# A change to a kernel

A Trainium2 kernel in raw Bass. Each change is traced through the code before it is run; then its result is given, and at the end why.

## The inputs

From the reference program:

~~~python
kernel_name = 'mk_adaln_ffn_d2_seqx_r8_3b3c16'
~~~

The reference program's inputs, by name, type and shape:

~~~text
x: float32 [32, 32, 256]
itok_B_0_7: int32 [32]
L0_cond_weights: float32 [8, 32, 32]
L0_ffn_Wr: float32 [8, 256]
L0_ffn_Wg: float32 [8, 176, 256]
L0_ffn_Wu: float32 [8, 176, 256]
L0_ffn_Wd: float32 [8, 256, 176]
L1_cond_Wg: float32 [256, 1024]
L1_cond_Wu: float32 [256, 1024]
L1_cond_Wd: float32 [1024, 256]
L1_cond_Ag: float32 [8, 256, 16]
L1_cond_Bg: float32 [8, 16, 1024]
L1_cond_Au: float32 [8, 256, 16]
L1_cond_Bu: float32 [8, 16, 1024]
L1_cond_Ad: float32 [8, 1024, 16]
L1_cond_Bd: float32 [8, 16, 256]
L1_ffn_router_w: float32 [16, 256]
L1_ffn_w_gate: float32 [16, 256, 176]
L1_ffn_w_up: float32 [16, 256, 176]
L1_ffn_w_down: float32 [16, 176, 256]
L1_ffn_sh_gate: float32 [256, 704]
L1_ffn_sh_up: float32 [256, 704]
L1_ffn_sh_down: float32 [704, 256]
L1_ffn_sh_gate_w: float32 [256, 1]
~~~

## The kernel

This version passes the check below. Parts that the changes do not touch are left out, as marked.

~~~python
from contextlib import ExitStack
import numpy as np
import concourse.bass as bass
from concourse import mybir
F32 = mybir.dt.float32
F32R = mybir.dt.float32r
BF16 = mybir.dt.bfloat16
I32 = mybir.dt.int32
U32 = mybir.dt.uint32
ALU = mybir.AluOpType
ACT = mybir.ActivationFunctionType
AX_X = mybir.AxisListType.X
P = 128
H = 256
KH = H // P
B, S = 32, 32
N = B * S
NT = N // P
HALF = N // 2
# ... lines 20 to 24 left out
CAP = max(1, int(1.25 * (N * 2 / E0)))
E1, K1 = 16, 4
# ... lines 27 to 29 left out
L0, COND, SH = 0, 1, 2
STAGES = (L0, COND, SH)
NC = {L0: E0 * I_EXP // P, COND: I_COND // P, SH: -(-I_SH // P)}
C0 = {st: sum(NC[o] for o in STAGES if o < st) for st in STAGES}
SLOT_TILES = N * K1 // P + E1 - 1
RING = 4
XG = 16
AHEAD = XG + 2
HALF_I = I_EXP // 2
GU_N = 2 * I_EXP
SLOT_COLS = SLOT_TILES + SLOT_TILES % 2
# ... lines 41 to 46 stand in the diff
WMAX = max(WIDTH.values())
SH_TAIL = I_SH - (NC[SH] - 1) * P
assert 2 * SH_TAIL == P
SM_A = 0
SM_BD = SM_A + KH * 2 * P
SM_SPLIT = SM_BD + H
SM_R0 = 0
SM_R1 = SM_R0 + KH * E0
R_N = SM_R1 + KH * LOGIT1
WD_CUT = -(-K1 * NT * (SLOT_COLS + ROUTE_N) // (4 * H))
WD_EXPERTS = ((WD_CUT, E1), (0, WD_CUT))
X_TOK_AT = 6 * 2 * H
CS_ID, CS_TRI, CS_N = 0, P, 2 * P
CB_F, CB_HI, CB_LO, CB_N = 0, E0, 2 * E0, 3 * E0
# ... lines 61 to 67 left out
CT_DUMP = CT_TOK + NT * K1
CT_P1 = CT_DUMP + SLOT_TILES
# ... lines 70 to 74 left out
def build(nc, d):
    with ExitStack() as ctx:
        def sb(name, shape, dt=F32):
            return ctx.enter_context(nc.sbuf_tensor(name, shape, dt))
        def sem(name):
            return ctx.enter_context(nc.semaphore(name))
        cst = sb("cst", [P, CS_N])
# ... lines 82 to 91 left out
        w1_lo = sb("w1_lo", [P, E1 * GU_N], F32R)
        w1_gu1 = sb("w1_gu1", [P, E1 * GU_N])
        oh_val_store = sb_under("oh_val_store", [P, K1 * NT * (SLOT_COLS + ROUTE_N)], BF16)
        lora_store = sb_under("lora_store", [P, E1 * 2 * H], F32R)
        w1_dn = sb("w1_dn", [P, E1 * 2 * H])
        def carve(store, sizes):
            at, parts_of = 0, []
            for n in sizes:
                parts_of.append(store[:, at:at + n])
# ... lines 101 to 113 left out
        w1_hi = sb("w1_hi", [P, E1 * GU_N], F32R)
# ... lines 115 to 130 left out
        r_w = sb("r_w", [P, NT, K1])
# ... lines 132 to 138 left out
        r_oh = sb("r_oh", [P, K1, NT, E1])
        r_ohb = sb("r_ohb", [P, K0, NT, E0], BF16)
        r_kept = sb("r_kept", [P, K1, NT, E1])
# ... lines 142 to 152 left out
        slot_k = sb("slot_k", [P, K1, NT])
        slot_i = sb("slot_i", [P, K1, NT], I32)
        place_i = sb("place_i", [P, 2, K1, NT], I32)
        place = sb("place", [P, 2, K1, NT], BF16)
        row_e = sb("row_e", [P, P, NT], BF16)
        tile_e = sb("tile_e", [P, SLOT_COLS, NT], BF16)
        planes = sb("planes", [P, K1, NT], BF16)
        got = sb("got", [P, SLOT_TILES])
        own_f = sb("own_f", [1, SLOT_TILES])
        own = sb("own", [1, SLOT_TILES], I32)
        empty = sb("empty", [P, SLOT_TILES])
        get_i = sb("get_i", [P, SLOT_TILES], I32)
        get = sb("get", [P, SLOT_TILES], I32)
        put = sb("put", [P, SLOT_TILES], U32)
        w_raw = [sb(f"w_raw{i}", [P, WMAX]) for i in range(2)]
        w_hi = [sb(f"w_hi{i}", [P, WMAX], F32R) for i in range(2)]
        w_lo = [sb(f"w_lo{i}", [P, WMAX], F32R) for i in range(2)]
        silu = [sb(f"silu{i}", [P, HALF]) for i in range(2)]
        hid = [sb(f"hid{i}", [P, HALF]) for i in range(2)]
        hid_hi = [sb(f"hid_hi{i}", [P, HALF], F32R) for i in range(2)]
        hid_lo = [sb(f"hid_lo{i}", [P, HALF], F32R) for i in range(2)]
        oh_row = oh_row_store[:].rearrange("p (r k t) -> p r k t", k=K1, t=NT)
        oh_tile, oh_val = carve(oh_val_store, [K1 * NT * SLOT_COLS, K1 * NT * ROUTE_N])
        oh_tile = oh_tile.rearrange("p (c k t) -> p c k t", k=K1, t=NT)
        oh_val = oh_val.rearrange("p (j c k t) -> p j c k t", j=2, k=K1, t=NT)
        wide = slice(WIDTH[SH], WIDTH[SH] + H)
        xg = carve(sb("xg", [P, 2 * H]), [H] * 2) + [w[i][:, wide] for w in (w_raw, w_hi, w_lo) for i in range(2)]
        xg += [wsel[:].rearrange("p t d -> p (t d)"), wsub[:].rearrange("p s d -> p (s d)"), r_cmp[:].rearrange("p e f -> p (e f)")]
        xg += carve(r_oh[:].rearrange("p k t e -> p (k t e)"), [H] * 2) + carve(r_kept[:].rearrange("p k t e -> p (k t e)"), [H] * 2)
        xg = [v.bitcast(F32) for v in xg] + [row_e[:, 0:P // 2].rearrange("p r t -> p (r t)").bitcast(F32)]
        xgT_hi = [sb(f"xgT_hi{i}", [P, P], F32R) for i in range(2)]
        xgT_lo = [sb(f"xgT_lo{i}", [P, P], F32R) for i in range(2)]
        xgT_1 = [sb(f"xgT_1{i}", [P, P]) for i in range(2)]
# ... lines 186 to 198 stand in the diff
            return ctx.enter_context(nc.psum_tensor(name, [P, 512], F32))
        Y = [[bank(f"y{m}{s}") for s in range(2)] for m in range(KH)]
        GU = [[bank(f"gu{s}{j}") for j in range(2)] for s in range(2)]
        HA = GU[1]
        logit_ps, rank_ps, combT_ps = GU[1][0], Y[0][1], Y[1]
        ROUTE, turn_ps = GU[1]
        at = np.cumsum([0, NT * LOGIT1, NT * E1, E1, ROUTE_N])
        logit1_ps, rank1_ps, count_ps, slot_ps = (ROUTE[:, a:b] for a, b in zip(at[:-1].tolist(), at[1:].tolist()))
        xgT_ps = [GU[1][1][:, i * H:(i + 1) * H] for i in range(2)]
        gu_ps = [GU[0][i][:, 0:GU_N] for i in range(2)]
        hidT_ps = [GU[1][0][0:HALF_I, i * H:(i + 1) * H] for i in range(2)]
        out_ps = [Y[0][i][:, 0:H] for i in range(2)]
        s_in = {k: sem("in_" + k) for k in ("cst", "idx", "small", "wsub", "xtok0", "xtok1", "xT", "cst0", "cst1", "routers", "idx_t", "sel")}
        s_raw = [sem(f"raw_landed{i}") for i in range(2)]
# ... lines 213 to 227 left out
        t_dn, t_put = sem("tile_down"), sem("tile_out_ready")
        s_y = [sem(f"choice_rows_written{j}") for j in range(RING)]
        s_fin, s_fadd = [sem(f"choices_landed{t}") for t in range(NT)], [sem(f"choices_added{t}") for t in range(NT)]
        s_out = sem("out_written")
        s_whi, s_whd = sem("w_hi_ready"), sem("w_hi_down_ready")
        s_wg, s_w = sem("w_gate_up_split"), sem("w_split")
        s_small = sem("small_split")
        s_g, s_u, s_d = sem("gate_done"), sem("up_done"), sem("down_done")
        s_silu, s_prod, s_h = sem("silu_done"), sem("prod_done"), sem("hid_done")
        s_hh, s_hl = sem("hid_hi_done"), sem("hid_lo_done")
        s_chain = sem("dve_chain")
        s_soh, s_ws8 = sem("subjects_ready"), sem("half_selected")
        s_blk, s_xc = sem("wblk_ready"), sem("cond0_done")
        s_x1 = sem("x1_ready")
        s_actf, s_acth, s_actl = sem("act_f_ready"), sem("act_hi_ready"), sem("act_lo_ready")
        s_cb16 = sem("consts_ready")
        s_logit, s_lgc, s_rlg, s_exp = sem("logits_done"), sem("logits_read"), sem("shifted_ready"), sem("exp_done")
        s_oh, s_rank = sem("onehot_ready"), sem("rank_done")
        s_cmb, s_cmbT, s_cmbS = sem("comb_ready"), sem("combT_done"), sem("combT_split_in_sbuf")
# ... lines 247 to 255 stand in the diff
            first, last = c * P // I_EXP, ((c + 1) * P - 1) // I_EXP
            cut = P // 2 if first == last else last * I_EXP - c * P
            return ((first, 0, cut), (last, cut, P))
        def pair(st, n, s):
            return GU[s if st == L0 or isinstance(n, int) and n == 2 * C0[COND] + 1 else 0]
        def run_tiles(eng, step):
            body = (SLOT_TILES - 2 * RING - 2) // RING
            for i in range(RING):
                step(i, i)
            with eng.Fori(0, body) as r:
                for j in range(RING):
                    step(RING + j + RING * r, j)
            for i in range(RING + RING * body, SLOT_TILES):
                step(i, i % RING)
        def gu_cols(st):
            return slice(0, 2 * KIN[st] * P)
        def split_cols(q):
            return slice(q * SPLIT_EXP * GU_N, (q + 1) * SPLIT_EXP * GU_N)
        def dn_cols(st):
            return slice(2 * KIN[st] * P, WIDTH[st])
        def select_subject(eng, t):
# ... lines 277 to 282 stand in the diff
            return bass.ds(i, 1)
        def isa(i, lo):
            return not isinstance(i, int) or i >= lo
        def below(i, hi):
            return not isinstance(i, int) or i < hi
        def run_chunks(eng, st, first, last, chunk):
            pairs = (last - first) // 2
            if pairs > 1:
                with eng.Fori(0, pairs) as i:
                    for k in range(2):
                        chunk(C0[st] + first + k + 2 * i, (C0[st] + first + k) % 2)
                first += 2 * pairs
            for c in range(first, last):
                chunk(C0[st] + c, (C0[st] + c) % 2)
        def wait_pos(eng, s, v):
            if not isinstance(v, int) or v > 0:
                eng.wait_ge(s, v)
        @block.sync
        def _(sp):
            sp.dma_start(idx_ti[:], d["idx_t"]).then_inc(s_in["idx_t"], 16)
            sp.dma_start(cst0[:], d["cst0"]).then_inc(s_in["cst0"], 16)
            sp.dma_start(wsub[:], d["wsub"]).then_inc(s_in["wsub"], 16)
            sp.dma_start(x_tok[:, 0:NT // 2], d["x_tok"][:, 0:NT // 2]).then_inc(s_in["xtok0"], 16)
            sp.dma_start(x_tok[:, NT // 2:], d["x_tok"][:, NT // 2:]).then_inc(s_in["xtok1"], 16)
            def raw(st, c, par):
                wait_pos(sp, s_w, c - 1)
                sp.dma_start(w_raw[par][:, 0:WIDTH[st]], d["w"][st][bass.ds(c - C0[st], 1)]
                             .rearrange("a p n -> (a p) n")).then_inc(s_raw[par], 16)
            def raw_first(st):
                for c in range(C0[st], C0[st] + 2):
                    raw(st, c, c % 2)
            def combs(st, c, par):
                wait_pos(sp, s_h, 2 * c - 2)
                for e, a, b in comb_rows(c):
                    sp.dma_start(comb_b[par][a:b], d["scr"][e:e + 1, :].unsqueeze(1).broadcast_to([1, b - a, N])
                                 ).then_inc(s_comb[par], 16)
            raw_first(L0)
            sp.dma_start(idx_i[:], d["idx"].broadcast_to([P, B])).then_inc(s_in["idx"], 16)
            sp.dma_start(cst[:], d["cst"]).then_inc(s_in["cst"], 16)
            sp.dma_start(routers[:], d["routers"]).then_inc(s_in["routers"], 16)
            sp.dma_start(sel_raw[0:CB_N], d["sel"]).then_inc(s_in["sel"], 16)
            sp.dma_start(small, d["small"]).then_inc(s_in["small"], 16)
            for c in range(2, 4):
                raw(L0, c, c % 2)
            sp.dma_start(xT[:], d["xT"]).then_inc(s_in["xT"], 16)
            sp.wait_ge(s_cmbF, 2)
            sp.dma_start(d["scr"], combT[0:E0, :]).then_inc(s_scr, 16)
            sp.wait_ge(s_scr, 16)
            def l0_chunk(c, par):
                combs(L0, c, par)
                raw(L0, c + 2, par)
# ... lines 334 to 337 left out
            sp.dma_start(cst1[:], d["cst1"]).then_inc(s_in["cst1"], 16)
            raw_first(COND)
            sp.wait_ge(s_h, 2 * NC[L0])
            def w1_piece(k):
                n = W1_EXP * GU_N
                sp.dma_start(w1_raw[:, k * n:(k + 1) * n], d["w1_gu"][:, k * n:(k + 1) * n]).then_inc(s_w1[k], 16)
                at = E1 * GU_N + k * n
                sp.dma_start(w1_gu1[:, k * n:(k + 1) * n], d["w1_gu"][:, at:at + n]).then_inc(s_w1g, 16)
            def cond_chunk(c, par):
                raw(COND, c, par)
                w1_piece(c - C0[COND])
            for k in range(2):
                w1_piece(k)
            for c in range(C0[COND] + 2, C0[COND] + NC[COND]):
                cond_chunk(c, c % 2)
            raw_first(SH)
            for c in range(C0[SH] + 2, C0[SH] + 4):
                raw(SH, c, c % 2)
            sp.wait_ge(s_x2c, 4)
            sp.dma_start(d["x2"].rearrange("(t p) h -> p t h", p=P), x_tok[:]).then_inc(s_x2, 16)
            raw(SH, C0[SH] + 4, C0[SH] % 2)
            sp.wait_ge(s_bd, 2)
            sp.wait_ge(s_x2, 16)
            def w1_dn_piece(k):
                w = slice(*(e * 2 * H for e in WD_EXPERTS[k]))
                sp.dma_start(w1_dn[0:HALF_I, w], d["w1_dn"][:, w]).then_inc(s_w1d, 16)
            w1_dn_piece(0)
            sp.wait_ge(s_slot, 2)
            w1_dn_piece(1)
            raw(SH, C0[SH] + 5, (C0[SH] + 5) % 2)
            for j in range(RING):
                sp.wait_ge(s_y[j], 16 * len(range(j, SLOT_TILES, RING)))
            for t in range(NT):
# ... lines 371 to 377 stand in the diff
        def _(pool):
            pool.wait_ge(s_in["wsub"], 16)
            pool.wait_ge(s_soh, 1)
            select_subject(nc.gpsimd, slice(NT // 2, NT)).then_inc(s_ws8, 1)
            def low(st, c, par):
                for rounded, split, w in ((s_whi, s_wg, gu_cols(st)), (s_whd, s_w, dn_cols(st))):
                    pool.wait_ge(rounded, c + 1)
                    nc.gpsimd.tensor_tensor(w_lo[par][:, w], w_raw[par][:, w], w_hi[par][:, w].bitcast(F32),
                                            ALU.subtract).then_inc(split, 1)
# ... lines 387 to 391 left out
            nc.gpsimd.tensor_tensor(small_lo[:], small, small_hi[:].bitcast(F32),
                                    ALU.subtract).then_inc(s_small, 1)
            run_chunks(pool, L0, 2, NC[L0], lambda c, par: low(L0, c, par))
            def w1_low(q):
                pool.wait_ge(s_w1h, q + 1)
                w = split_cols(q)
                nc.gpsimd.tensor_tensor(w1_lo[:, w], w1_raw[:, w], w1_hi[:, w].bitcast(F32),
                                        ALU.subtract).then_inc(s_w1l, 1)
            for k in range(NC[COND]):
                low(COND, C0[COND] + k, (C0[COND] + k) % 2)
                if k:
                    w1_low(k - 1)
            low(SH, C0[SH], C0[SH] % 2)
            w1_low(NC[COND] - 1)
            for k in range(1, 3):
                low(SH, C0[SH] + k, (C0[SH] + k) % 2)
# ... lines 408 to 412 left out
            def scatter(i, j):
                pool.wait_ge(t_put, i + 1)
                nc.gpsimd.indirect_dma_start(d["y_k"], bass.IndirectOffsetOnAxis(ap=put[:, i:i + 1], axis=0), t_out[j], None
                                             ).then_inc(s_y[j], 16)
            def step(i, j):
                scatter(i, j)
                if i < SLOT_TILES - AHEAD:
# ... lines 420 to 424 left out
            for i in range(SLOT_TILES):
                step(i, i % RING)
        @block.scalar
        def _(act):
            A = nc.scalar
            def round_gate_up(st, c, par):
                act.wait_ge(s_raw[par], 8 * (c - par) + 16)
                wait_pos(act, s_d if st == COND else s_u, 2 * c - 2)
                w = gu_cols(st)
                A.activation(w_hi[par][:, w], w_raw[par][:, w], ACT.Copy).then_inc(s_whi, 1)
            def round_down(st, c, par):
                wait_pos(act, s_d, 2 * c - 2)
                w = dn_cols(st)
                A.activation(w_hi[par][:, w], w_raw[par][:, w], ACT.Copy).then_inc(s_whd, 1)
# ... lines 439 to 441 left out
            def silu_of(st, n, s, tail=False):
                act.wait_ge(*((s_u, n + 1) if tail else (s_g, n + 1)))
                wait_pos(act, s_prod, n - 1)
                gate = pair(st, n, s)[s if tail else 0][0:SH_TAIL if tail else P]
                A.activation(silu[s][rows(tail)], gate, ACT.Silu).then_inc(s_silu, 1)
            def hid_high(st, n, s, tail=False):
                if st == L0:
                    act.wait_ge(s_h, n + 1)
                else:
                    act.wait_ge(s_prod, n + 1)
                wait_pos(act, s_d, n - 1)
                A.activation(hid_hi[s][rows(tail)], hid[s][rows(tail)], ACT.Copy).then_inc(s_hh, 1)
# ... lines 454 to 467 left out
            for s in range(2):
                act.wait_ge(s_xc, s + 1)
                for m in range(KH):
                    A.activation(act_f[:, m, half(s)], Y[m][s][:], ACT.Copy).then_inc(s_actf, 1)
            for s in range(2):
                for m in range(KH):
                    act.wait_ge(s_actf, s * KH + m + 1)
                    A.activation(act_hi[:, m, half(s)], act_f[:, m, half(s)], ACT.Copy).then_inc(s_acth, 1)
            act.wait_ge(s_rlg, 1)
            A.activation(r_ex[:, :, 0:E0], r_lg[:, :, 0:E0], ACT.Exp).then_inc(s_exp, 1)
            for n in range(4):
                silu_of(L0, n, n % 2)
                if n == 1:
                    for s in range(2):
                        act.wait_ge(s_cmbS, s + 1)
                        A.activation(combT[0:E0, half(s)], combT_ps[s][0:E0, :], ACT.Copy).then_inc(s_cmbF, 1)
                if n == 2:
                    round_gate_up(L0, 2, 0)
            for c in range(SPREAD):
                for s in range(2):
                    act.wait_ge(s_sprd, 2 * c + s + 1)
                    A.activation(comb_b[c][:, half(s)], Y[c][s][:], ACT.Copy).then_inc(s_sprS, 1)
# ... lines 490 to 493 left out
            for s in range(2):
                for m in range(KH):
                    act.wait_ge(s_x1, s * KH + m + 1)
                    A.activation(act_hi[:, m, half(s)], xT[:, m, half(s)], ACT.Copy).then_inc(s_acth, 1)
            for s in range(2):
                for j in range(2):
                    act.wait_ge(s_lam, 2 * s + j + 1)
                    A.activation(la_hi[:, j, half(s)], la[:, j, half(s)], ACT.Copy).then_inc(s_lah, 1)
            def w1_high(q):
                act.wait_ge(s_w1[q], 16)
                w = split_cols(q)
                A.activation(w1_hi[:, w], w1_raw[:, w], ACT.Copy).then_inc(s_w1h, 1)
            for k in range(NC[COND]):
                c = C0[COND] + k
                chunk_of(COND, SH if k == NC[COND] - 1 else None)(c, c % 2)
                w1_high(k)
            for s in range(2):
                act.wait_ge(s_lam, 4 + s + 1)
                A.activation(la_hi[:, 0, half(s)], la[:, 0, half(s)], ACT.Copy).then_inc(s_lah, 1)
            for s in range(2):
                act.wait_ge(s_bd, s + 1)
                for m in range(KH):
                    A.activation(act_f[:, m, half(s)], Y[m][s][:], ACT.Copy).then_inc(s_actf, 1)
            c = C0[SH]
            def turned(b):
                act.wait_ge(s_x2t, b + 1)
                A.activation(x_tok[:, 2 * b:2 * b + 2].rearrange("p t h -> p (t h)"), turn_ps[:],
                             ACT.Copy).then_inc(s_x2c, 1)
            def turned_in(i, par):
# ... lines 523 to 525 left out
                A.activation(xgT_hi[par][:], xgT_ps[par][:, 0:P], ACT.Copy).then_inc(t_xh, 1)
                A.activation(xgT_1[par][:], xgT_ps[par][:, P:2 * P], ACT.Copy).then_inc(t_xTs, 1)
            def shared(k, s, behind_silu=None):
                silu_of(SH, 2 * (c + k) + s, s)
                if behind_silu:
                    behind_silu()
                hid_high(SH, 2 * (c + k) + s, s)
            def gate_spread(s):
                act.wait_ge(s_sgp, s + 1)
                A.activation(sg_b[:, half(s)], turn_ps[:], ACT.Copy).then_inc(s_sgb, 1)
            def sized(f, k):
                f(SH, c + k, (c + k) % 2)
            sized(round_weights, 1)
            shared(0, 0, lambda: turned(0))
            act.wait_ge(s_rlg, 2)
            A.activation(r_ex[:], r_lg[:], ACT.Exp).then_inc(s_exp, 1)
            shared(0, 1, lambda: turned(1))
            sized(round_gate_up, 2)
            turned(2)
            shared(1, 0, lambda: turned(3))
            sized(round_down, 2)
            shared(1, 1)
            sized(round_gate_up, 3)
            gate_spread(0)
            shared(2, 0)
            sized(round_down, 3)
            gate_spread(1)
# ... lines 553 to 561 stand in the diff
                if isa(i, 2):
                    act.wait_ge(t_hd, i - 1)
# ... lines 564 to 577 stand in the diff
                s, n, tail = u % 2, 2 * (c + NA) + u, u >= 2
                if tail:
                    act.wait_ge(s_u, n + 1)
                else:
# ... lines 582 to 589 stand in the diff
            def chain(ins):
                count[0] += 1
                ins.then_inc(s_chain, 1)
                dve.wait_ge(s_chain, count[0])
            V = nc.vector
            blkm = cst0[:, CI_BLK:CI_BLK + BG]
            dve.wait_ge(s_in["idx_t"], 16)
            chain(V.tensor_copy(idx_t[:], idx_ti[:]))
            dve.wait_ge(s_in["cst0"], 16)
# ... lines 599 to 602 left out
            for q in range(4):
                t = slice(q * NT // 4, (q + 1) * NT // 4)
# ... lines 605 to 615 left out
            dve.wait_ge(s_in["cst"], 16)
            V.tensor_copy(tri[:], cst[:, CS_TRI:CS_TRI + P]).then_inc(s_cb16, 1)
# ... lines 618 to 620 left out
            def act_low(base, src):
                for s in range(2):
                    for m in range(KH):
                        dve.wait_ge(s_acth, base + s * KH + m + 1)
                        V.tensor_tensor(act_lo[:, m, half(s)], src(m, s), act_hi[:, m, half(s)].bitcast(F32),
                                        ALU.subtract).then_inc(s_actl, 1)
            def shift(lg, ne):
                chain(V.reduce_max(r_max[:], lg, axis=AX_X))
                return V.tensor_tensor(r_lg[:, :, 0:ne], lg, r_max[:].unsqueeze(2).broadcast_to([P, NT, ne]),
                                       ALU.subtract)
# ... lines 631 to 636 left out
            def top(ne, between=None):
                for t in range(NT):
                    ins = V.max(r_top[:, t, :], r_gate[:, t, 0:ne])
                chain(ins)
                if between:
                    between()
                for t in range(NT):
                    ins = V.max_index(r_idx[:, t, :], r_top[:, t, :], r_gate[:, t, 0:ne])
# ... lines 645 to 654 left out
            def product(st, n, s, out, tail=False):
                dve.wait_ge(s_u, n + 1)
                dve.wait_ge(s_silu, n + 1)
                up = pair(st, n, s)[s if tail else 1]
                V.tensor_tensor(out[rows(tail)], silu[s][rows(tail)], up[rows(tail)], ALU.mult).then_inc(s_prod, 1)
            def weigh(st, c, par, s, src):
                dve.wait_ge(s_prod, 2 * c + s + 1)
# ... lines 662 to 666 left out
            def hid_low(n, s, tail=False):
                dve.wait_ge(s_hh, n + 1)
                wait_pos(dve, s_d, n - 1)
                V.tensor_tensor(hid_lo[s][rows(tail)], hid[s][rows(tail)], hid_hi[s][rows(tail)].bitcast(F32),
                                ALU.subtract).then_inc(s_hl, 1)
# ... lines 672 to 690 left out
            for k in range(K0):
                ins = V.scalar_tensor_tensor(out=r_kept[:, k, :, 0:E0], in0=rank[:, k], scalar=float(CAP),
                                             in1=r_ohb[:, k], op0=ALU.is_le, op1=ALU.mult)
            chain(ins)
            for k in range(K0):
                ins = V.tensor_tensor(r_oh[:, k, :, 0:E0], r_kept[:, k, :, 0:E0],
# ... lines 697 to 701 left out
            V.tensor_tensor(lo, f, hi, ALU.subtract).then_inc(s_cmb, 1)
# ... lines 703 to 710 left out
            dve.wait_ge(s_hl, 2)
# ... lines 712 to 717 left out
            for s in range(2):
                dve.wait_ge(s_d, 2 * C0[COND] - 1 + s)
                for m in range(KH):
                    V.tensor_tensor(xT[:, m, half(s)], xT[:, m, half(s)], Y[m][s][:], ALU.add).then_inc(s_x1, 1)
                for m in range(KH):
                    dve.wait_ge(s_acth, 4 + s * KH + m + 1)
                    V.tensor_tensor(act_lo[:, m, half(s)], xT[:, m, half(s)], act_hi[:, m, half(s)].bitcast(F32),
                                    ALU.subtract).then_inc(s_actl, 1)
# ... lines 726 to 730 left out
            def lora_low(j, s, done):
                dve.wait_ge(s_lah, done)
                V.tensor_tensor(la_lo[:, j, half(s)], la[:, j, half(s)], la_hi[:, j, half(s)].bitcast(F32),
                                ALU.subtract).then_inc(s_lal, 1)
# ... lines 735 to 746 left out
            V.tensor_copy(planes[:].rearrange("p k t -> p (k t)"), cst1[:, CT_TOK:CT_TOK + NT * K1]).then_inc(s_ct, 1)
# ... lines 748 to 752 left out
            for s in range(2):
# ... lines 754 to 756 left out
                for m in range(KH):
                    dve.wait_ge(s_acth, 8 + s * KH + m + 1)
                    V.tensor_tensor(act_lo[:, m, half(s)], act_f[:, m, half(s)], act_hi[:, m, half(s)].bitcast(F32),
                                    ALU.subtract).then_inc(s_actl, 1)
# ... lines 761 to 765 left out
            def weights_low(k, w, rounded, split):
                par = (c + k) % 2
                dve.wait_ge(rounded, c + k + 1)
                dve.wait_ge(split, c + k)
                V.tensor_tensor(w_lo[par][:, w], w_raw[par][:, w], w_hi[par][:, w].bitcast(F32),
                                ALU.subtract).then_inc(split, 1)
            def gate_up_low(k):
                weights_low(k, gu_cols(SH), s_whi, s_wg)
            def down_low(k):
                weights_low(k, dn_cols(SH), s_whd, s_w)
            dve.wait_ge(s_logit, 2)
            chain(V.tensor_copy(r_logit[:], logit1_ps.rearrange("p (t e) -> p t e", t=NT)))
            for t in range(NT):
                ins = V.max(r_top[:, t, :], r_logit[:, t, 0:E1])
            chain(ins)
            for t in range(NT):
                ins = V.max_index(r_idx[:, t, :], r_top[:, t, :], r_logit[:, t, 0:E1])
# ... lines 783 to 789 left out
            V.tensor_tensor(multi[:], r_kept[:, 0], r_kept[:, 1], ALU.add).then_inc(s_oh, 1)
# ... lines 791 to 793 left out
            V.tensor_tensor(r_lg[:, :, E1 + 1:], r_top[:, :, 0:K1], peak.broadcast_to([P, NT, K1]),
                            ALU.subtract).then_inc(s_rlg, 1)
# ... lines 796 to 819 left out
            def slot_rows(h):
                ks, dim = slice(h * OH_HALF, (h + 1) * OH_HALF), [P, P, OH_HALF, NT]
                V.tensor_tensor(oh_row[:, :, ks], row_e[:].unsqueeze(2).broadcast_to(dim),
                                place[:, 0, ks].unsqueeze(1).broadcast_to(dim), ALU.is_equal)
            def slot_values(h):
                ks, dim = slice(h * OH_HALF, (h + 1) * OH_HALF), [P, SLOT_COLS, OH_HALF, NT]
# ... lines 826 to 839 left out
            V.tensor_scalar(r_max[:], r_ex[:, :, E1], 1.0, None, ALU.add)
# ... lines 841 to 843 left out
            chain(V.tensor_tensor(r_w[:], r_ex[:, :, E1 + 1:], r_rec[:].unsqueeze(2).broadcast_to([P, NT, K1]), ALU.mult))
            chain(V.reduce_sum(r_sum[:], r_w[:], axis=AX_X))
            chain(V.tensor_scalar(r_sum[:], r_sum[:], 1e-9, None, ALU.max))
            chain(V.reciprocal(r_rec[:], r_sum[:]))
            chain(V.tensor_tensor(r_w[:], r_w[:], r_rec[:].unsqueeze(2).broadcast_to([P, NT, K1]), ALU.mult))
            shared_prod(1, 1)
            dve.wait_ge(s_slot, 2)
            chain(V.reduce_sum(got[:], slot_ps.rearrange("p (j c) -> p c j", j=2)[:, 0:SLOT_TILES], axis=AX_X))
            chain(V.tensor_scalar(get_i[:], got[:], -1.0, 0.0, ALU.add, ALU.max))
            V.tensor_scalar(get[:], get_i[:], N - 1, None, ALU.bitwise_and).then_inc(t_get, 1)
            shared_low(1, 1)
            chain(V.scalar_tensor_tensor(out=empty[:], in0=got[:], scalar=0.0, in1=cst1[:, CT_DUMP:CT_DUMP + SLOT_TILES],
                                         op0=ALU.is_equal, op1=ALU.mult))
            V.scalar_tensor_tensor(out=put[:], in0=got[:], scalar=-1.0, in1=empty[:], op0=ALU.add, op1=ALU.add)
            gate_up_low(3)
            dim = [1, SLOT_TILES, E1]
            V.tensor_tensor(own_cmp, cst1[0:1, CT_TILE:CT_TILE + SLOT_TILES].unsqueeze(2).broadcast_to(dim),
                            upto[0:1, :].unsqueeze(1).broadcast_to(dim), ALU.is_ge).then_inc(s_own, 1)
            shared_prod(2, 0)
            dve.wait_ge(s_own, 1)
            chain(V.reduce_sum(own_f[:], own_cmp, axis=AX_X))
            V.tensor_scalar(own[:], own_f[:], float(E1 - 1), None, ALU.min).then_inc(s_ids, 1)
            shared_low(2, 0)
            down_low(3)
            shared_prod(2, 1)
            shared_low(2, 1)
# ... lines 870 to 876 stand in the diff
                V.tensor_tensor(xgT_lo[par][:], xgT_ps[par][:, 0:P], xgT_hi[par][:].bitcast(F32),
# ... lines 878 to 884 stand in the diff
                dve.wait_ge(s_sgb, 2)
                dve.wait_ge(s_d, 2 * (C0[SH] + NA) - 1 + s)
                for m in range(KH):
                    V.tensor_tensor(gated[s][:, m], Y[m][s][:], sg_b[:, half(s)], ALU.mult).then_inc(s_gated, 1)
            def add_x1(s):
                dve.wait_ge(s_gated, KH * (s + 1))
                for m in range(KH):
                    V.tensor_tensor(xT[:, m, half(s)], xT[:, m, half(s)], gated[s][:, m], ALU.add).then_inc(s_res, 1)
# ... lines 893 to 898 left out
            def output(i, j):
                dve.wait_ge(t_dn, i + 1)
                if isa(i, RING):
                    dve.wait_ge(s_y[j], 4 * (i - j))
                V.tensor_copy(t_out[j], out_ps[j % 2]).then_inc(t_put, 1)
            def turned_hidden(i, par):
                dve.wait_ge(t_hT, SLOT_TILES if not below(i, SLOT_TILES - 2) else i + 1)
                if isa(i, 2):
                    dve.wait_ge(t_dn, i - 1)
                V.tensor_copy(t_hidT[par][:].rearrange("p k n -> p (k n)"), hidT_ps[par]).then_inc(t_hTs, 1)
            def step(i, j):
                hidden(i, j % 2)
                if below(i, SLOT_TILES - 1):
                    turned_low(i + 1, 1 - j % 2)
                if isinstance(i, int) and i < 2:
# ... lines 914 to 924 stand in the diff
            output(last - 1, (last - 1) % RING)
            output(last, last % RING)
            def late_product(u):
                s, n, tail = u % 2, 2 * (c + NA) + u, u >= 2
                dve.wait_ge(s_u, n + 1)
# ... lines 930 to 940 stand in the diff
                else:
# ... lines 942 to 976 stand in the diff
            def mm3(out, w, x, start, stop):
                T.matmul(out, w[0], x[0], start=start, stop=False)
                T.matmul(out, w[0], x[1], start=False, stop=False)
                return T.matmul(out, w[1], x[0], start=False, stop=stop)
            def parts(t, *ix):
                return tuple(a[ix] for a in t)
            ACTV, SMALL, LA = (act_hi, act_lo), (small_hi, small_lo), (la_hi, la_lo)
            A = slice(None)
            for s in range(2):
                pe.wait_ge(s_in[f"xtok{s}"], 16)
                for t in range(s * NT // 2, (s + 1) * NT // 2):
                    pe.wait_ge(s_blk, t // 2 + 1)
                    for m in range(KH):
                        last = T.matmul(Y[m][s][:, (t % 4) * P:(t % 4 + 1) * P], x_tok[:, t, m * P:(m + 1) * P],
                                        wblk[:, t].rearrange("p b d -> p (b d)"), start=True, stop=True)
                last.then_inc(s_xc, 1)
            def logits(ps, done, off, ne):
                pe.wait_ge(s_in["routers"], 16)
                for t in range(NT):
                    if t % 4 == 0:
                        pe.wait_ge(s_actf, done + (t // 4 + 1) * KH)
                    for k in range(KH):
                        last = T.matmul(ps[:, t * ne:(t + 1) * ne], act_f[:, k, t * P:(t + 1) * P],
                                        routers[:, off + k * ne:off + (k + 1) * ne], start=k == 0, stop=k == KH - 1)
                last.then_inc(s_logit, 1)
            eye = cst[:, CS_ID:CS_ID + P]
            def comb_transposed():
                pe.wait_ge(s_cmb, 1)
                for t in range(NT):
                    ins = T.transpose(combT_ps[t // 4][0:CB_N, (t % 4) * P:(t % 4 + 1) * P], comb[:, t], eye)
                    if t % 4 == 3:
                        ins.then_inc(s_cmbT, 1)
            def comb_spread():
                pe.wait_ge(s_sel, 1)
                for c in range(SPREAD):
                    for s in range(2):
# ... lines 1013 to 1015 left out
                        T.matmul(Y[c][s][:], sel[0:CB_N, c * P:(c + 1) * P], combT_r[0:CB_N, half(s)], start=True,
                                 stop=True).then_inc(s_sprd, 1)
            def ranks():
# ... lines 1019 to 1022 left out
                T.matmul(rank_ps[:, 0:total], tri[:], oh, start=True, stop=False)
                for b in range(1, K0 * NT):
                    last = T.matmul(rank_ps[:, b * E0:total], ones[:], oh[:, 0:total - b * E0], start=False,
                                    stop=b == K0 * NT - 1)
                last.then_inc(s_rank, 1)
            def gate_up(st, c, par, s, lora=False, between=None, tail=False):
                n, K = 2 * c + s, KIN[st]
                back = 2 if st == L0 or tail and s == 1 else 1
                if s == 0:
                    pe.wait_ge(s_wg, c + 1)
                if not (lora and s == 1):
                    wait_pos(pe, s_silu, n + 1 - back)
                    if st == L0 or between:
                        wait_pos(pe, s_prod, n + 1 - back)
                if tail:
# ... lines 1038 to 1040 left out
                    last.then_inc(s_u, 1)
                    return
                for j, done in ((0, s_g), (1, s_u)):
                    if j and between:
                        between()
                    if j and st != L0 and not between and not (lora and s == 1):
                        wait_pos(pe, s_prod, n + 1 - back)
# ... lines 1048 to 1055 left out
            def down(st, c, par, s, start=False, stop=False, tail=False):
                n = 2 * c + s
                if s == 0:
                    pe.wait_ge(s_w, c + 1)
                pe.wait_ge(s_hh, n + 1)
                pe.wait_ge(s_hl, n + 1)
                order = (KH, 0, 1) if stop and st == COND else range(MOUT[st])
                for m in order:
                    if start and m == KH:
                        pe.wait_ge(s_prod, 2 * C0[COND] + 2)
# ... lines 1066 to 1206 left out
            def tile_gate_up(i, par, e):
# ... lines 1208 to 1210 left out
                w_hi, w_lo = (w[:, bass.ds(e * GU_N, GU_N)] for w in (w1_hi, w1_lo))
# ... lines 1212 to 1216 left out
                T.matmul(gu_ps[par], xgT_lo[par][:], w_hi, start=False, stop=True).then_inc(t_gu, 1)
# ... lines 1218 to 1224 left out
            def tile_down(i, par, e):
# ... lines 1226 to 1231 left out
                last.then_inc(t_dn, 1)
# ... lines 1233 to 1264 left out
            pe.wait_ge(s_silu, 2 * (c + NA))
            tile_gate_up(0, 0, e[2])
            pe.wait_ge(s_prod, 2 * (c + NA))
# ... lines 1268 to 1270 left out
            loops = (SLOT_TILES - RING - 1) // body
            end = RING + body * loops
# ... lines 1273 to 1278 left out
            for i in range(RING):
                e = step(i, i, e, first=i == 0)
            hold(e)
            with pe.Fori(0, loops) as r:
                e = take()
                for j in range(body):
                    e = step(RING + j + body * r, (RING + j) % XG, e)
                hold(e)
            e = take()
            for i in range(end, SLOT_TILES):
                e = step(i, i % XG, e, more=i < SLOT_TILES - 1)
            last = SLOT_TILES - 1
# ... lines 1291 to 1293 left out
            def late_gate_up(s):
                k4 = c + NA
                pe.wait_ge(s_wg, k4 + 1)
                for j, done in ((0, s_g), (1, s_u)):
                    for k in range(KH):
                        off = (j * KH + k) * P
                        ins = mm3(GU[s][j][:], parts((w_hi[k4 % 2], w_lo[k4 % 2]), A, slice(off, off + P)),
                                  parts(ACTV, A, k, half(s)), k == 0, k == KH - 1)
                    ins.then_inc(done, 1)
            def late_tail(s):
                k5 = c + NA + 1
                pe.wait_ge(s_wg, k5 + 1)
                pe.wait_ge(s_silu, 2 * (c + NA) + s + 1)
                for k in range(KH):
                    ins = mm3(GU[s][0][:], parts((w_hi[k5 % 2], w_lo[k5 % 2]), A, slice(k * P, (k + 1) * P)),
# ... lines 1309 to 1322 stand in the diff
                late_gate_up(s)
            for s in range(2):
                late_tail(s)
            pe.wait_ge(t_put, SLOT_TILES)
            for s in range(2):
# ... lines 1328 to 1333 stand in the diff
    def cols(w):
        return w.reshape(k // P, P, n, P).transpose(2, 1, 0, 3).reshape(n, P, k)
    return np.ascontiguousarray(np.concatenate([cols(gate), cols(up), down.reshape(n, P, -1)], axis=2))
def on_partitions(w):
    return w.reshape(KH, P, -1).transpose(1, 0, 2)
def kernel(**inputs):
    import concourse.bacc as bacc
    from concourse.bass_utils import run_bass_kernel_spmd as run
    a = {k: np.asarray(v) for k, v in inputs.items()}
    x = a["x"].reshape(N, H)
    flat = lambda w: w.transpose(1, 0, 2).reshape(w.shape[1], -1)
    w0 = chunks(a["L0_ffn_Wg"].reshape(-1, H).T, a["L0_ffn_Wu"].reshape(-1, H).T,
                a["L0_ffn_Wd"].transpose(0, 2, 1).reshape(-1, H))
# ... lines 1347 to 1353 left out
    rest = np.zeros((1, P, WIDTH[SH]), np.float32)
# ... lines 1355 to 1359 left out
    w1_dn = a["L1_ffn_w_down"].reshape(E1, 2, HALF_I, H).transpose(2, 0, 1, 3).reshape(HALF_I, -1)
# ... lines 1361 to 1363 left out
    routers = np.concatenate([
        on_partitions(a["L0_ffn_Wr"].T).reshape(P, -1),
        on_partitions(np.concatenate([a["L1_ffn_router_w"].T, a["L1_ffn_sh_gate_w"], np.zeros((H, 1), np.float32)],
                                     axis=1)).reshape(P, -1)], axis=1)
    cst = np.zeros((P, CS_N), np.float32)
    cst[:, CS_ID:CS_ID + P] = np.eye(P)
    cst[:, CS_TRI:CS_TRI + P] = np.triu(np.ones((P, P)))
# ... lines 1371 to 1379 left out
    cst1[:, CT_TOK:CT_TOK + NT * K1] = P * np.arange(NT * K1)
    cst1[:, CT_P1] = np.arange(P) + 1
    cst1[:, CT_DUMP:CT_DUMP + SLOT_TILES] = N * K1 + np.arange(P)[:, None] + P * (np.arange(SLOT_TILES) % RING) + 1
# ... lines 1383 to 1404 left out
~~~

## The check

Each version is built for the chip and then run in the instruction-level simulator with its race detector on. The run must end, and the outputs must be finite and agree with the reference within bounds. A version can fail by a data race, a semaphore race, a deadlock, NaN or inf, wrong values, a read of memory that it has not written, or a refusal by the build. The simulator fills memory that was never written with NaN and refuses most reads of bytes that still belong to an earlier tile.

## Change 1, to the kernel above

~~~diff
--- before.py
+++ after.py
@@ -41,6 +41,7 @@
 ROUTE_N = 2 * SLOT_COLS
 NA = 4
 OH_HALF = K1 // 2
+ON_PE = 5
 KIN = {st: KH + (st == COND) for st in STAGES}
 MOUT = {st: KH + (st == COND) for st in STAGES}
 WIDTH = {st: (2 * KIN[st] + MOUT[st]) * P for st in STAGES}
@@ -186,13 +187,12 @@
         t_silu = [silu[i][:, 0:I_EXP] for i in range(2)]
         t_hid = [hid[i][:, 0:I_EXP] for i in range(2)]
         t_hidT = [sb(f"t_hidT{i}", [HALF_I, 2, P]) for i in range(2)]
-        t_out = [w_raw[i // 2][:, (i % 2) * H:(i % 2 + 1) * H] for i in range(RING)]
+        t_out = [w_raw[i][:, q * H:(q + 1) * H] for i, q in ((0, 1), (1, 0), (1, 1), (0, 0))]
         base = act_f[:].rearrange("p k n -> p (k n)").rearrange("p (t h) -> p t h", t=NT)
         late_f = xT[:].rearrange("p k n -> p (k n)")
         late_silu = [silu[0][:], silu[1][:], late_f[:, 0:HALF], late_f[:, HALF:2 * HALF]]
         late_hid = [hid[0][:], hid[1][:], late_f[:, 2 * HALF:3 * HALF], late_f[:, 3 * HALF:]]
-        late_hi = [hid_hi[0][:], hid_hi[1][:], w1_hi[:, 0:HALF], w1_hi[:, HALF:2 * HALF]]
-        late_lo = [hid_lo[0][:], hid_lo[1][:], w1_lo[:, 0:HALF], w1_lo[:, HALF:2 * HALF]]
+        diags = w1_dn[:, 3 * K1 * H:3 * K1 * H + (NT - ON_PE) * K1 * P]
         own_cmp = act_f[0:1, 0, 0:SLOT_TILES * E1].rearrange("p (i e) -> p i e", e=E1)
         y_in = [v.rearrange("p (k h) -> p k h", k=K1) for v in carve(w1_gu1, [K1 * H] * 5) + carve(w1_dn, [K1 * H] * 3)]
         def bank(name):
@@ -247,9 +247,14 @@
         s_cmbF, s_sel, s_sprd, s_sprS = sem("combT_in_sbuf"), sem("sel_ready"), sem("comb_spread"), sem("comb_spread_sbuf")
         s_la, s_lam, s_lah, s_lal = sem("lora_done"), sem("lora_masked"), sem("lora_hi"), sem("lora_lo")
         s_bd, s_ha = sem("cond_done"), sem("lora_down_done")
+        s_diag, s_ysum = sem("weights_on_diagonals"), sem("choices_summed")
         s_own, s_ct = sem("experts_compared"), sem("slot_tables_ready")
         s_gated, s_res = sem("shared_gated"), sem("residual_out")
         block = ctx.enter_context(nc.Block())
+        sum_ps = [GU[0][0], GU[0][1], GU[1][0], GU[1][1]]
+        def diag(t, k):
+            at = ((t - ON_PE) * K1 + k) * P
+            return diags[:, at:at + P]
         def half(s):
             return slice(s * HALF, (s + 1) * HALF)
         def comb_rows(c):
@@ -277,6 +282,7 @@
             dim = [P, t.stop - t.start, S, SUBJ]
             return eng.tensor_tensor(wsel8[:, t], wsub[:].rearrange("p s d -> p d s").unsqueeze(1).broadcast_to(dim),
                                      subj_oh[:, t].unsqueeze(2).broadcast_to(dim), ALU.mult)
+        tail_cols = slice(0, KH * P)
         def rows(tail):
             return slice(SH_TAIL if tail else 0, P)
         def tile(i):
@@ -371,7 +377,7 @@
                 sp.dma_start(y_in[t], d["y_k"][0:N * K1].rearrange("(k n) h -> n k h", k=K1)[t * P:(t + 1) * P]
                              ).then_inc(s_fin[t], 16)
             for t in range(NT):
-                sp.wait_ge(s_fadd[t], K1 + 1)
+                sp.wait_ge(s_fadd[t], K1 + 1 if t < ON_PE else 2)
                 sp.dma_start(d["out"][t * P:(t + 1) * P], base[:, t]).then_inc(s_out, 16)
             sp.wait_ge(s_out, 16 * NT)
         @block.gpsimd
@@ -553,9 +559,7 @@
             shared(2, 1)
             sized(round_gate_up, 4)
             shared(3, 0)
-            sized(round_down, 4)
             shared(3, 1, lambda: turned_in(0, 0))
-            sized(round_gate_up, 5)
             def step(i, j):
                 par = j % 2
                 act.wait_ge(t_gu, i + 1)
@@ -564,14 +568,17 @@
                 A.activation(t_silu[par], gu_ps[par][:, 0:I_EXP], ACT.Silu).then_inc(t_act, 1)
                 if below(i, SLOT_TILES - 1):
                     turned_in(i + 1, 1 - par)
-                if isinstance(i, int) and i == 0:
-                    sized(round_down, 5)
                 if isinstance(i, int) and 1 <= i < 3:
                     act.wait_ge(s_bt, i)
                     for b in range(2):
                         t = (i - 1) * NT // 2 + 2 * b
                         A.activation(base[:, t:t + 2].rearrange("p t h -> p (t h)"), Y[b][i - 1][:],
                                      ACT.Copy).then_inc(s_bc, 1)
+                if isinstance(i, int) and i == 2:
+                    par = (c + 5) % 2
+                    act.wait_ge(s_raw[par], 8 * (c + 5 - par) + 16)
+                    act.wait_ge(s_u, 2 * (c + NA))
+                    A.activation(w_hi[par][:, tail_cols], w_raw[par][:, tail_cols], ACT.Copy).then_inc(s_whi, 1)
             run_tiles(act, step)
             act.wait_ge(t_hd, SLOT_TILES)
             for u in range(4):
@@ -582,8 +589,11 @@
                     act.wait_ge(s_g, n + 1)
                 gate = GU[s][0][0:SH_TAIL if tail else P]
                 A.activation(late_silu[u][rows(tail)], gate, ACT.Silu).then_inc(s_silu, 1)
-                act.wait_ge(s_prod, n + 1)
-                A.activation(late_hi[u][rows(tail)], late_hid[u][rows(tail)], ACT.Copy).then_inc(s_hh, 1)
+                if u == 1:
+                    act.wait_ge(t_dn, SLOT_TILES)
+                    for t in range(ON_PE, NT):
+                        for k in range(K1):
+                            A.activation(diag(t, k), cst[:, CS_ID:CS_ID + P], ACT.Copy, scale=r_w[:, t, k:k + 1]).then_inc(s_diag, 1)
         @block.vector
         def _(dve):
             count = [0]
@@ -870,7 +880,6 @@
             gate_up_low(4)
             shared_prod(3, 0)
             shared_low(3, 0)
-            down_low(4)
             shared_prod(3, 1)
             def turned_low(i, par):
                 dve.wait_ge(t_xTs, i + 1)
@@ -878,7 +887,6 @@
                                 ALU.subtract).then_inc(t_xl, 1)
             turned_low(0, 0)
             shared_low(3, 1)
-            gate_up_low(5)
             gated = [base[:, s * NT // 2:(s + 1) * NT // 2].rearrange("p t h -> p (t h)")
                      .rearrange("p (m n) -> p m n", m=KH) for s in range(2)]
             def gate_shared(s):
@@ -914,11 +922,12 @@
                     add_x1(i)
                     if i == 0:
                         gate_shared(1)
-                        down_low(5)
                 if isa(i, 1):
                     turned_hidden(i - 1, 1 - j % 2)
                 if isa(i, 2):
                     output(i - 2, (j - 2) % RING)
+                if isinstance(i, int) and i == 2:
+                    weights_low(5, tail_cols, s_whi, s_wg)
             run_tiles(dve, step)
             last = SLOT_TILES - 1
             turned_hidden(last, last % 2)
@@ -930,11 +939,6 @@
                 dve.wait_ge(s_silu, n + 1)
                 up = GU[s][0 if tail else 1]
                 V.tensor_tensor(late_hid[u][rows(tail)], late_silu[u][rows(tail)], up[rows(tail)], ALU.mult).then_inc(s_prod, 1)
-            def late_low(u):
-                n, tail = 2 * (c + NA) + u, u >= 2
-                dve.wait_ge(s_hh, n + 1)
-                V.tensor_tensor(late_lo[u][rows(tail)], late_hid[u][rows(tail)], late_hi[u][rows(tail)].bitcast(F32),
-                                ALU.subtract).then_inc(s_hl, 1)
             def add_choice(t, k):
                 if k:
                     dve.wait_ge(s_fadd[t], k)
@@ -942,35 +946,31 @@
                     dve.wait_ge(s_fin[t], 16)
                 V.scalar_tensor_tensor(out=base[:, t], in0=y_in[t][:, k], scalar=r_w[:, t, k:k + 1], in1=base[:, t],
                                        op0=ALU.mult, op1=ALU.add).then_inc(s_fadd[t], 1)
-            def add_choices(t):
+            def add_choices(t0, t1):
                 for k in range(K1):
-                    for u in range(t, t + 2):
-                        add_choice(u, k)
+                    for t in range(t0, t1):
+                        add_choice(t, k)
             def add_shared(t):
                 s, q = t // (NT // 2), t % (NT // 2)
                 dve.wait_ge(s_d, 2 * (c + NC[SH]) - 1 + s)
-                dve.wait_ge(s_fadd[t], K1)
+                if t < ON_PE:
+                    dve.wait_ge(s_fadd[t], K1)
                 V.scalar_tensor_tensor(out=base[:, t], in0=Y[q // 2][s][:, (q % 2) * H:(q % 2 + 1) * H], scalar=sg[:, t:t + 1],
                                        in1=base[:, t], op0=ALU.mult, op1=ALU.add).then_inc(s_fadd[t], 1)
             dve.wait_ge(t_hT, SLOT_TILES)
-            late_product(0)
-            late_low(0)
-            late_product(1)
-            late_low(1)
-            for u in (2, 3):
+            def add_sum(t):
+                dve.wait_ge(s_ysum, t - ON_PE + 1)
+                dve.wait_ge(s_fadd[t], 1)
+                V.tensor_tensor(base[:, t], base[:, t], sum_ps[t - ON_PE][:, 0:H], ALU.add).then_inc(s_fadd[t], 1)
+            for u in range(4):
                 late_product(u)
-                late_low(u)
             dve.wait_ge(s_bc, 2 * KH)
-            add_choices(0)
-            add_choices(2)
-            for t in range(4):
+            add_choices(0, 2)
+            add_choices(2, 5)
+            for t in range(NT):
                 add_shared(t)
-            add_choices(4)
-            for t in range(4, 6):
-                add_shared(t)
-            add_choices(6)
-            for t in range(6, NT):
-                add_shared(t)
+            for t in range(ON_PE, NT):
+                add_sum(t)
         @block.tensor
         def _(pe):
             T = nc.tensor
@@ -1309,14 +1309,12 @@
                               parts(ACTV, A, k, half(s)), k == 0, k == KH - 1)
                 ins.then_inc(s_u, 1)
             def late_down(q, s, tail):
-                par, n, u = (c + q) % 2, 2 * (c + q) + s, 2 * (q - NA) + s
-                pe.wait_ge(s_w, c + q + 1)
-                pe.wait_ge(s_hh, n + 1)
-                pe.wait_ge(s_hl, n + 1)
+                par, u = (c + q) % 2, 2 * (q - NA) + s
+                pe.wait_ge(s_prod, 2 * (c + NA) + u + 1)
                 for t in range(NT // 2):
-                    ins = mm3(Y[t // 2][s][:, (t % 2) * H:(t % 2 + 1) * H],
-                              parts((late_hi[u], late_lo[u]), rows(tail), slice(t * P, (t + 1) * P)),
-                              parts((w_hi[par], w_lo[par]), rows(tail), dn_cols(SH)), not tail and t % 2 == 0, tail and t % 2 == 1)
+                    ins = T.matmul(Y[t // 2][s][:, (t % 2) * H:(t % 2 + 1) * H],
+                                   late_hid[u][rows(tail), t * P:(t + 1) * P], w_raw[par][rows(tail), dn_cols(SH)],
+                                   start=not tail and t % 2 == 0, stop=tail and t % 2 == 1)
                 ins.then_inc(s_d, 1)
             pe.wait_ge(t_hd, SLOT_TILES)
             for s in range(2):
@@ -1328,6 +1326,12 @@
                 late_down(NA, s, False)
             for s in range(2):
                 late_down(NA + 1, s, True)
+            for t in range(ON_PE, NT):
+                pe.wait_ge(s_diag, (t - ON_PE + 1) * K1)
+                pe.wait_ge(s_fin[t], 16)
+                for k in range(K1):
+                    ins = T.matmul(sum_ps[t - ON_PE][:, 0:H], diag(t, k), y_in[t][:, k], start=k == 0, stop=k == K1 - 1)
+                ins.then_inc(s_ysum, 1)
 def chunks(gate, up, down):
     k, i = gate.shape
     n = i // P
~~~

### Trace

1. The hunks, in order.
- `ON_PE = 5`, a new constant.
- `t_out` slots are permuted over `w_raw`. `late_hi` and `late_lo` go. `diags` is a view of `w1_dn`.
- `s_diag` and `s_ysum` are new; `sum_ps` views the four GU banks; `diag(t, k)` picks 128 columns.
- `tail_cols` = 0:256.
- SP waits `s_fadd[t]` at 5 for t<5, else 2.
- ACT drops `round_down` 4 and 5 and moves the rounding of chunk 5 (columns 0:256) to the end of step 2. The late loop drops `hid_hi` and builds diagonals at u==1.
- DVE drops `down_low(4)`, `gate_up_low(5)`, `down_low(5)`; step 2 ends with `weights_low(5, tail_cols, ...)`. `late_low` goes, and the choices are split 5/3 with `add_sum`.
- PE `late_down` becomes one fp32 matmul on `late_hid` and `w_raw`; a final loop sums choices into `sum_ps`.

2. Geometry. WIDTH[SH] = (4+2)·128 = 768, `dn_cols(SH)` = 512:768, WIDTH[COND] = 1152. The new slots are t_out[0] = `w_raw[0][256:512]`, t_out[1] = `w_raw[1][0:256]`, t_out[2] = `w_raw[1][256:512]`, t_out[3] = `w_raw[0][0:256]`. None touches 512:768, and the `xg` views start at 768. The down weights that `late_down` now reads raw therefore stay intact.

3. Which buffer holds chunk c+5? Its parity is that of C0[SH]+5, with C0[SH] = E0·I_EXP/128 + NC[COND]. E0, I_EXP and I_COND are in lines left out. The printed carve `[K1 * H] * 5` from `w1_gu1` needs 16·2·I_EXP ≥ 5120, so I_EXP ≥ 160; the fact that a sixth kilo-column went elsewhere hints at I_EXP < 192. I_EXP = 176 (704/4, with I_SH = 5.5·128 = 704) and E0 = 8 (`r_oh` has E1 = 16 and is cut to `0:E0`) would give 11 chunks. The pieces `w1_piece(k)` split 16 experts over NC[COND], which points to an even count. C0[SH] is then odd and chunk 5 sits in `w_raw[0]`. This is an inference, but the permutation agrees: moving `w_raw[0][0:256]` to the last slot only makes sense if the tail columns are there.

4. Is the tail read before it is overwritten, with chunk 5 in `w_raw[0]`? DVE `weights_low(5, ...)` is issued at step 2 and waits `s_whi` ≥ c+6, which follows ACT's read. t_out[3], the only slot on 0:256, is first written by `output(3)` at step 5. ACT's read is covered by that wait, and DVE's own by the wait of `output(3)` for `t_dn` ≥ 4, since PE's work behind it waited for DVE's `turned_hidden(3)`, which is issued after the read.

5. Is the chunk 5 landing itself ordered before t_out[0]? SP's `raw(SH, C0[SH] + 5, ...)` writes `w_raw[par][:, 0:768]`, which includes 256:512. DVE step 2 runs `output(0, 0)`, whose wait is `dve.wait_ge(t_dn, i + 1)` = 1, followed by `V.tensor_copy(t_out[j], ...)` into `w_raw[0][256:512]`. Only afterwards, at the end of that step, does `weights_low` wait for `s_whi` c+6.
The first printed waiter on this load's `s_raw` is ACT's new line `act.wait_ge(s_raw[par], 8 * (c + 5 - par) + 16)`, itself last in ACT step 2. What DVE takes from ACT before `output(0)` is `t_act` for tile 2 and `t_xTs` for tile 3, both issued before that wait.

6. Could another path close it? `t_dn` ≥ 1 comes from PE, which needs the expert down weights. Even a wait on `s_w1d` proves only `w1_dn_piece`, issued by SP just before chunk 5's load; the Trainium skill's DMA page says completion is not FIFO per issuing engine, and that only a full completion count shows landing. SP's later waits on `s_y` do not return to DVE before `output(0)`. Formerly `gate_up_low(5)` stood before `run_tiles(dve, step)`, behind `s_whi` c+6, so every `output` followed the landing. That edge is removed. The slot's columns are unread by the tail matmul, but the DMA still writes them; a late landing would replace rows that the scatter sends to `y_k`. Parts of PE's and Pool's tile loops are left out, but no printed line gives an alternative edge. If chunk 5 were in `w_raw[1]`, the first slot there would be t_out[1] at step 3, after `weights_low`, and the landing would be ordered before it.

7. Does the moved rounding deadlock? ACT waits `s_u` 2(c+4), met by chunk 3 before the tiles, and chunk 5's load needs `s_w` c+4, from `down_low(3)`. DVE step 3 starts with tile 3's hidden product, which needs an ACT instruction after step 2 anyway. No cycle appears. `s_wg` goes c+5 to c+6, and `late_tail` waits k5+1 = c+6, so the counts agree.

8. `late_down` reads `w_raw`: chunk 4 reaches PE through `s_wg` c+5, chunk 5 through c+6. `late_hid` is covered by `s_prod` 2(c+4)+u+1. Both operands are fp32 on the same rows, 64:128 for the tail. With `s_w` staying at c+4, no remaining printed wait asks for more.

9. Diagonals: `diags` covers 3072:4608 of `w1_dn` (8192 columns), and y_in[5..7] end at 3072. ACT waits `t_dn` SLOT_TILES before overwriting the expert weights. PE waits `s_diag` 4, 8, 12 and `s_fin[t]`. `diag.T @ y` gives the weighted row.

10. `sum_ps` uses GU[0][0], GU[0][1], GU[1][0]. Could ACT or DVE still be reading them? PE has passed `late_down(NA+1, 1, True)`, which waits for the last product; that product follows the last SiLU. Closed.

11. `s_fadd[t]` for t ≥ 5: `add_shared` gives 1, `add_sum` waits for 1 and gives 2, as SP expects. For t<5 the total is 4+1 = 5.

12. Weighing: sums, counts and late stages hold. The one fault found is an unordered pair of writes to `w_raw[0][:, 256:512]`: the chunk 5 load and `output(0)`. It depends on the inferred parity, which the slot permutation supports. The forecast is a data race reported at tile step 2.

Verdict before the run: it fails with a data race (chance of passing: 24 in 100).

### Result

The version failed with a data race.

~~~text
RaceCondition: Single-core race (core 0)
WRITE(w_raw0) without proper synchronization with prior op WRITE(w_raw0) that updates raw_landed0 to 208, but this WRITE only waited on raw_landed0 >= 192. The prior op is SDMA packets on HWDGE queue of SP (qSPDynamicHW) engines 0,1,2,3,4,5,6,7,8,9,10,11,12,13,14,15 (#74 on engine 0).
Prior Instruction I-165 :  SP DMACopy wait:S[w_split]>=23 out=[dt.float32@w_raw0_set:[[1152, 128], [1, 768]]] in=[dt.float32@in_ws_set+491520:[[768, 128], [1, 768]]] queue=qSPDynamicHW mode=Copy oob_is_err=True cce_op=AluOpType.bypass single_packet=False ant_dge_precooked=True  update:S[raw_landed0]+=16
Current Instruction I-1770 : DVE TensorCopy wait:S[tile_down]>=1 out=[dt.float32@w_raw0_set+256:[[1152, 128], [1, 256]]] in=[dt.float32@y00_set:[[512, 128], [1, 256]]]  update:S[tile_out_ready]++1
~~~

## Trying a fix

Steps 5 and 6 found it: I-165 is the chunk 5 load, taking `raw_landed0` to 208; I-1770 is `output(0)` after `tile_down` ≥ 1, knowing only 192. With c = 19, `8 * (c + 5 - par) + 16` gives 208, the wait DVE needs before that copy.

~~~diff
--- before.py
+++ after.py
@@ -925,4 +925,7 @@
                 if isa(i, 1):
                     turned_hidden(i - 1, 1 - j % 2)
+                if isinstance(i, int) and i == 2:
+                    raw_par = (c + 5) % 2
+                    dve.wait_ge(s_raw[raw_par], 8 * (c + 5 - raw_par) + 16)
                 if isa(i, 2):
                     output(i - 2, (j - 2) % RING)
~~~

The wait counts the whole chunk 5 load before `output(0)` and, by queue order, before every later slot write. It asks nothing of ACT: the load needs `s_w` 23, from `down_low(3)`, and `s_slot` 2, both earlier in DVE's stream, so no cycle is expected. No later load increments this semaphore. The main risk is a second fault in the late stages or diagonals that the first race hid, partly behind left-out lines. Chance of passing: 83 in 100.

The patched version passed the check.

The run confirms that the added wait orders `output(0, 0)` behind the whole chunk 5 load, and no second fault showed; the patched version was not run on a chip. It cures the fault. ACT's later rounding and the raw fp32 `late_down` stay. Chunk 4 needs no such wait: `gate_up_low(4)` already stands before the tile loop.

## Why change 1 failed

The deciding rule is the Trainium skill's DMA page: a transfer has landed only once its full completion count has arrived. Before the change, `gate_up_low(5)` stood before `run_tiles(dve, step)`, behind ACT's rounding of chunk 5, and so protected every slot write. A chip could be harmed: a late landing would overwrite output rows before the scatter reads them (not run).

The trace in hindsight. The forecast before the run was right. Steps 5 and 6 decided it. Step 3 guessed the parity from left-out constants; the message settles it: the load's wait of 23 = C0[SH] + 4 gives C0[SH] = 19, odd, which agrees with the guessed 11 plus an implied 8. Step 5's `t_act` wait and step 7's hidden product rest on left-out lines. The report settles step 6's doubt about another path, and the patched version, which adds only the missing wait, passed.

To carry over. When a change moves a wait on a load later, or reassigns scratch slots inside the load's buffer, list every reader and writer that now runs before the wait and that no other edge orders behind the landing, and compare its columns with all those the DMA writes, including columns of the load that nobody reads.
